# A change to a kernel

A Trainium2 kernel in Tile for eight cores. Each change is traced through the code before it is run; then its result is given, and at the end why.

## The inputs

From the reference program:

~~~python
kernel_name = 'mk_seq_preln_d1_jaxref_r8_61f6dc'
_drawn_inputs = setup_float32
def setup_float32(seed: int=0):
    np.random.seed(seed)
    _w = jnp.asarray
    def _L0_attn_setup():
        import jax, jax.numpy as jnp
        import numpy as np
        N_HEADS = 16
        HEAD_DIM = 64
        ROPE_THETA = 10000.0
        EPS = 1e-06
        def _rmsnorm(x, w):
            rms = jnp.sqrt(jnp.mean(jnp.square(x), axis=-1, keepdims=True) + EPS)
            return x / rms * w
        def _rope(x, cos, sin):
            x1, x2 = jnp.split(x, 2, axis=-1)
            return jnp.concatenate([x1 * cos - x2 * sin, x1 * sin + x2 * cos], axis=-1)
        key = jax.random.key(0)
        ks = jax.random.split(key, 3)
        B, T, C = (2, 256, 128)
        x = jax.random.normal(ks[0], (B, T, C), dtype=jnp.float32)
        wqkv = jax.random.normal(ks[1], (3 * N_HEADS * HEAD_DIM, C), dtype=jnp.float32) * C ** (-0.5)
        wo = jax.random.normal(ks[2], (C, N_HEADS * HEAD_DIM), dtype=jnp.float32) * (N_HEADS * HEAD_DIM) ** (-0.5)
        q_norm_w = jnp.ones((HEAD_DIM,), dtype=jnp.float32)
        k_norm_w = jnp.ones((HEAD_DIM,), dtype=jnp.float32)
        return {'x': x, 'wqkv': wqkv, 'wo': wo, 'q_norm_w': q_norm_w, 'k_norm_w': k_norm_w}
    _L0_attn_in = _L0_attn_setup()
    def _L0_ffn_setup():
        import math
        import jax, jax.numpy as jnp
        import numpy as np
        NUM_EXPERTS = 16
        TOP_K = 2
        CAPACITY_FACTOR = 1.25
        key = jax.random.key(0)
        k1, k2, k3, k4 = jax.random.split(key, 4)
        d, dff, E = (128, 512, NUM_EXPERTS)
        x = jax.random.normal(k1, (4, 256, d), dtype=jnp.float32)
        router_w = jax.random.normal(k2, (E, d), dtype=jnp.float32) * d ** (-0.5)
        router_b = jnp.zeros((E,), dtype=jnp.float32)
        w1 = jax.random.normal(k3, (E, d, dff), dtype=jnp.float32) * 0.02
        b1 = jnp.zeros((E, dff), dtype=jnp.float32)
        w2 = jax.random.normal(k4, (E, dff, d), dtype=jnp.float32) * 0.02
        b2 = jnp.zeros((E, d), dtype=jnp.float32)
        return {'x': x, 'router_w': router_w, 'router_b': router_b, 'w1': w1, 'b1': b1, 'w2': w2, 'b2': b2}
    _L0_ffn_in = _L0_ffn_setup()
    _d = {'L0_attn_x': _L0_attn_in['x'], 'L0_attn_wqkv': _L0_attn_in['wqkv'], 'L0_attn_wo': _L0_attn_in['wo'], 'L0_attn_q_norm_w': _L0_attn_in['q_norm_w'], 'L0_attn_k_norm_w': _L0_attn_in['k_norm_w'], 'L0_ffn_router_w': _L0_ffn_in['router_w'], 'L0_ffn_router_b': _L0_ffn_in['router_b'], 'L0_ffn_w1': _L0_ffn_in['w1'], 'L0_ffn_b1': _L0_ffn_in['b1'], 'L0_ffn_w2': _L0_ffn_in['w2'], 'L0_ffn_b2': _L0_ffn_in['b2']}
    _x0 = _d['L0_attn_x']
    _d['L0_attn_x'] = jax.random.normal(jax.random.fold_in(jax.random.key(0), 1), (8, 512, 128), dtype=_x0.dtype)
    del _x0
    return _d
def setup_float32(seed=0):
    import zlib
    import numpy as np
    out = dict(_drawn_inputs(seed))
    spreads = {'L0_attn_q_norm_w': (1.0, 0.2),
     'L0_attn_k_norm_w': (1.0, 0.2),
     'L0_ffn_router_b': (0.0, 0.294),
     'L0_ffn_b1': (0.0, 0.455),
     'L0_ffn_b2': (0.0, 0.1)}
    factors = {}
    for name, (base, spread) in spreads.items():
        noise = np.random.default_rng([zlib.crc32(name.encode()), seed]).standard_normal(out[name].shape)
        drawn = base * np.exp(spread * noise) if base else spread * noise
        out[name] = jnp.asarray(drawn.astype(out[name].dtype))
    for name, factor in factors.items():
        out[name] = (out[name] * factor).astype(out[name].dtype)
    return out
def setup_inputs():
    return {k: jnp.asarray(v).astype(jnp.bfloat16) for k, v in setup_float32(0).items()}
~~~

## The kernel

This version passes the check below. Parts that the changes do not touch are left out, as marked.

~~~python
import numpy as np
import ml_dtypes
import concourse.bass as bass
import concourse.tile as tile
from concourse import mybir
BF = mybir.dt.bfloat16
F32 = mybir.dt.float32
I32 = mybir.dt.int32
ALU = mybir.AluOpType
ACTF = mybir.ActivationFunctionType
AX = mybir.AxisListType
T, C, H, D, E, F = 512, 128, 16, 64, 16, 512
NT = T // 128
CAP = 640
LIMIT = 60.0
def input_shard_spec():
    return {"L0_attn_x": (("core_a", "core_b", "hbm"), None, None)}
def _consts():
    p = np.arange(128)
    ident = np.eye(128)
    blk = (p[:, None] // 32 == p[None, :] // 32) / 64.0
    tri = (p[None, :] >= p[:, None]).astype(np.float64)
    su = (p[:, None] < p[None, :]).astype(np.float64)
# ... lines 24 to 38 stand in the diff
    x, wqkv, wo = ins["L0_attn_x"], ins["L0_attn_wqkv"], ins["L0_attn_wo"]
    qw, kw = ins["L0_attn_q_norm_w"], ins["L0_attn_k_norm_w"]
    rw, rb = ins["L0_ffn_router_w"], ins["L0_ffn_router_b"]
    w1, b1, w2, b2 = ins["L0_ffn_w1"], ins["L0_ffn_b1"], ins["L0_ffn_w2"], ins["L0_ffn_b2"]
    out = outs[0]
    cb_d = nc.inline_tensor(_consts(), name="kconst_bf")
    rm_d = nc.inline_tensor(np.tril(np.ones((8, 8), np.float32), -1), name="kconst_rank")
    fc_d = nc.inline_tensor(_fconsts(), name="kconst_f32")
    from contextlib import ExitStack
    ET = mybir.EngineType
    with ExitStack() as st:
        cp = st.enter_context(tc.sbuf_pool(name="const", bufs=1))
        wks = ExitStack()
        wk = wks.enter_context(tc.sbuf_pool(name="work", bufs=2))
        st.enter_context(tc.manual_schedule(engines={ET.PE, ET.Activation, ET.DVE, ET.Pool}))
        ps = ExitStack()
        ps_s = ps.enter_context(tc.psum_pool(name="ps_s", bufs=2))
        ps_o = ps.enter_context(tc.psum_pool(name="ps_o", bufs=1))
        ps_m = ps.enter_context(tc.psum_pool(name="ps_m", bufs=2))
        V, S, P, X = nc.vector, nc.scalar, nc.gpsimd, nc.tensor
        zt = cp.tile([128, 512], BF, name="zt")
        V.memset(zt[:], 0.0)
        def warm(n):
            pw = ps_m.tile([128, 512], F32, name="m")
            for _ in range(n):
                X.matmul(pw[:], zt[:, 0:128], zt[:], start=True, stop=True)
        warm(8)
        xs = cp.tile([128, NT, C], BF, name="xs")
        nc.sync.dma_start(out=xs[:], in_=x.rearrange("b (p j) c -> p (b j) c", j=NT))
        wrow = cp.tile([4, 32], BF, name="wrow")
        S.dma_start(out=wrow[0:2, :], in_=qw.rearrange("(h i) -> h i", h=2))
        S.dma_start(out=wrow[2:4, :], in_=kw.rearrange("(h i) -> h i", h=2))
        S.preload_act_table_set("natural_log_exp_and_others")
        cb = cp.tile([128, 648], BF, name="cb")
        nc.sync.dma_start(out=cb[:], in_=cb_d[:, 0:648])
        wqk = cp.tile([128, 4, 2, 2, C], BF, name="wqk")
        def load_qk(g):
            for n in range(2):
                for h in range(2):
                    src = wqkv[1024 * n + 256 * g:1024 * n + 256 * g + 256, :].rearrange("(j h i) c -> h j i c", j=4, h=2)[h]
                    nc.sync.dma_start(out=wqk[:, g, n, h, :], in_=src)
        load_qk(0)
        cs = cp.tile([128, 1024], BF, name="cs")
        nc.sync.dma_start(out=cs[:], in_=cb_d[:, 648:648 + 1024])
        wvs = cp.tile([128, 8, C], BF, name="wvs")
        nc.sync.dma_start(out=wvs[:], in_=wqkv[2048:3072, :].rearrange("(n p) c -> p n c", p=128))
        for g in range(1, 4):
            load_qk(g)
        wosb = cp.tile([128, 8, 128], BF, name="wosb")
# ... lines 88 to 102 stand in the diff
        w2sb = cp.tile([128, E, 4, C], BF, name="w2sb")
        for q in range(4):
            nc.sync.dma_start(out=w1sb[:, 4 * q:4 * q + 4], in_=w1.rearrange("e d f -> d e f")[:, 4 * q:4 * q + 4])
            nc.sync.dma_start(out=w2sb[:, 4 * q:4 * q + 4], in_=w2.rearrange("e (k p) d -> p e k d", p=128)[:, 4 * q:4 * q + 4])
        ident, blk, tri, su, ones = (cb[:, 128 * i:128 * i + 128] for i in range(5))
        cos, sin = cs[:, 0:512], cs[:, 512:1024]
        pid = nc.gpsimd.partition_id()
        rmask = cp.tile([128, 8], F32, name="rmask")
        nc.gpsimd.dma_start(out=rmask[:], in_=rm_d[bass.ds(pid, 1), :].broadcast_to([128, 8]))
        va = cp.tile([128, NT, H, 65], BF, name="va")
        P.memset(va[:, :, :, 64:65], 1.0)
        st6 = wk.tile([128, NT, 6], F32, name="l1st")
        mv = wk.tile([128, NT, 2], F32, name="l1mv")
        rs = wk.tile([128, NT], F32, name="l1rs")
        for t in range(NT):
            V.bn_stats(out=st6[:, t, :], in_=xs[:, t, :])
        for t in range(NT):
            V.bn_aggr(out=mv[:, t, :], in_=st6[:, t, :])
        S.activation(out=rs[:], in_=mv[:, :, 1], func=ACTF.Ln, bias=1e-5)
        S.activation(out=rs[:], in_=rs[:], func=ACTF.Exp, scale=-0.5)
        wexp = cp.tile([4, 4, 32], BF, name="wexp")
        V.tensor_copy(wexp[:], wrow[:].unsqueeze(1).broadcast_to([4, 4, 32]))
        wf = cp.tile([128, 4], F32, name="wf")
        pr = ps_m.tile([128, 4], F32, name="m")
        X.matmul(pr[:], wexp[:].rearrange("k j i -> k (j i)"), ident[0:4, 0:4], start=True, stop=True)
        xn = cp.tile([128, NT, C], BF, name="xn")
        for t in range(NT):
            (V if t < 3 else P).tensor_scalar(out=xn[:, t, :], in0=xs[:, t, :], scalar1=mv[:, t, 0:1], scalar2=rs[:, t:t + 1], op0=ALU.subtract, op1=ALU.mult)
        S.copy(wf[:], pr[:])
        tab = cp.tile([128, 4, 2, 512], BF, name="tab")
        def table(eng, i):
            tr, hf = ((cos, 0), (sin, 1), (sin, 0), (cos, 1))[i]
            for n in range(2):
                eng.tensor_scalar(out=tab[:, i, n, :], in0=tr, scalar1=wf[:, 2 * n + hf:2 * n + hf + 1], scalar2=0.125 if n == 0 else 1.0, op0=ALU.mult, op1=ALU.mult)
        wqT = cp.tile([128, 4, 2, 2, 128], BF, name="wqT")
        def trans_qk(g, evac):
            pw = ps_m.tile([128, 512], BF, name="m")
            for n in range(4):
                X.transpose(pw[:, 128 * n:128 * n + 128], wqk[:, g, n // 2, n % 2, :], ident)
            evac(wqT[:, g].rearrange("c n h m -> c (n h m)"), pw[:])
        xT = cp.tile([128, T], BF, name="xT")
        pt = ps_m.tile([128, 512], BF, name="m")
        for t in range(NT):
            X.transpose(pt[:, 128 * t:128 * t + 128], xn[:, t, :], ident)
        V.tensor_copy(xT[:].rearrange("c (p j) -> c j p", j=NT), pt[:].rearrange("c (j p) -> c j p", j=NT))
        trans_qk(0, S.copy)
        table(P, 1)
# ... lines 150 to 153 left out
        def trans_v(b, evac):
            pw = ps_m.tile([128, 512], BF, name="m")
            for n in range(4):
                X.transpose(pw[:, 128 * n:128 * n + 128], wvs[:, 4 * b + n, :], ident)
            evac(wvT[:, 512 * b:512 * b + 512], pw[:])
        def v_proj(t, b, evac):
            pv = ps_m.tile([128, 512], F32, name="m")
            X.matmul(pv[:], xT[:, 128 * t:128 * t + 128], wvT[:, 512 * b:512 * b + 512], start=True, stop=True)
            evac(va[:, t, 8 * b:8 * b + 8, 0:64], pv[:].rearrange("p (h d) -> p h d", d=64))
        woT = cp.tile([128, 8, 128], BF, name="woT")
        rwT = cp.tile([128, 16], BF, name="rwT")
        b1T = cp.tile([128, 64], F32, name="b1T")
        def trans_wo(b, evac):
            pw = ps_m.tile([128, 512], BF, name="m")
            for n in range(4):
                X.transpose(pw[:, 128 * n:128 * n + 128], wosb[:, 4 * b + n, :], ident)
            evac(woT[:, 4 * b:4 * b + 4].rearrange("c n e -> c (n e)"), pw[:])
        def trans_small():
            pr = ps_m.tile([128, 16], BF, name="m")
            X.transpose(pr[:], rwsb[:], ident[0:16, 0:16])
            V.tensor_copy(rwT[:], pr[:])
            pr = ps_m.tile([128, 64], BF, name="m")
            X.transpose(pr[:], b1sb[:], ident[0:64, 0:64])
            V.tensor_copy(b1T[:], pr[:])
        oT = cp.tile([128, 8, T], BF, name="oT")
# ... lines 179 to 181 left out
        G = [dict() for _ in range(4)]
        def proj(g, hf, evq, evk):
            d = G[g]
            qkx = d["qk%d" % hf] = wk.tile([128, 2, 512], BF, name="qk%d" % hf)
            for n, ev in enumerate((evq, evk)):
                pq = ps_m.tile([128, 512], F32, name="m")
                X.matmul(pq[:], wqT[:, g, n, hf, :], xT[:], start=True, stop=True)
                ev(qkx[:, n, :], pq[:])
# ... lines 190 to 193 left out
        def rope(g):
# ... lines 195 to 197 left out
            P.tensor_mul(tb[:], B[:], tab[:, 1])
# ... lines 199 to 206 left out
        def ln(g, n):
# ... lines 208 to 210 left out
            S.activation(out=d["ln"][:, n, :], in_=d["p%d" % n][:], func=ACTF.Ln, bias=1e-6)
        def rstd(g):
            d = G[g]
            d["rr"] = wk.tile([128, 2, 512], BF, name="rr")
            S.activation(out=d["rr"][:], in_=d["ln"][:], func=ACTF.Exp, scale=-0.5)
# ... lines 216 to 219 left out
        def fin_b(g, eng):
            ta, tb, td, te = G[g]["t"]
            eng.tensor_sub(ta[:], ta[:], tb[:])
# ... lines 223 to 227 left out
        def scores(g, j):
# ... lines 229 to 232 left out
            w = T - 128 * j
            sp = [ps_s.tile([128, 2, 512], F32, name="s") for _ in range(2)]
            for hf, R in enumerate((RBa, RAa)):
                for h in range(4):
                    b = 32 * h
                    X.matmul(sp[h // 2][:, h % 2, 0:w], R[b:b + 32, g, 1, 128 * j:128 * j + 128], R[b:b + 32, g, 0, 128 * j:T], start=hf == 0, stop=hf == 1, tile_position=(b, 0))
            for hp in range(2):
                S.activation(out=pT[:, 2 * hp:2 * hp + 2, offs[j]:offs[j] + w], in_=sp[hp][:, :, 0:w], func=ACTF.Exp)
        def sel(g, j):
            v = G[g]["pT"][:, :, offs[j]:offs[j] + 128]
            P.affine_select(out=v, in_=v, pattern=[[0, 4], [1, 128]], compare_op=ALU.is_ge, fill=0.0, base=0, channel_multiplier=-1)
# ... lines 244 to 254 left out
        def norm(g, ip):
# ... lines 256 to 259 left out
            V.tensor_mul(d["ob"][:, 2 * ip:2 * ip + 2], pov[:, :, :, 0:64], rd[:].unsqueeze(3).broadcast_to([128, 2, 4, 64]))
        def pvt(g, ip, last=False):
            d = G[g]
            pt = ps_m.tile([128, 2, 256], BF, name="m")
            for i in range(2):
                for n in range(2):
                    X.transpose(pt[:, n, 128 * i:128 * i + 128], d["ob"][:, 2 * ip + i, 2 * n:2 * n + 2, :].rearrange("p h d -> p (h d)"), ident)
            V.tensor_copy(oT[:, 2 * g:2 * g + 2, 256 * ip:256 * ip + 256], pt[:])
        vc, sc = V.tensor_copy, S.copy
        def proj2(g, hf, pool, nm, evac):
# ... lines 270 to 274 left out
            evac(qkx[:], pq[:])
        def v_pair(t, b, evac):
# ... lines 277 to 279 left out
            evac(va[:, t:t + 2, 8 * b:8 * b + 8, 0:64], pv[:].rearrange("p t (h d) -> p t h d", d=64))
        d = G[0]
        proj2(0, 0, ps_s, "s", sc)
        proj2(0, 1, ps_s, "s", vc)
        trans_qk(1, sc)
        square(0, 0)
        d["sq1"] = wk.tile([128, 2, 512], BF, name="sq1")
        S.activation(out=d["sq1"][:], in_=d["qk1"][:], func=ACTF.Square)
        rope(0)
        warm(3)
        trans_v(0, sc)
# ... lines 291 to 298 left out
        proj2(1, 0, ps_o, "o", sc)
        proj(1, 1, sc, sc)
        square(1, 0)
        square(1, 1)
        trans_qk(2, sc)
        warm(6)
        def wo_part(lo, hi, px, stop=False):
            for t in range(NT):
                for n in range(lo, hi):
                    X.matmul(px[:, t, :], oT[:, n, t:T:NT], woT[:, n, :], start=n == 0 and t == 0, stop=stop and t == NT - 1 and n == hi - 1)
        am = cp.tile([4, 1], BF, name="am")
        V.tensor_reduce(out=am[:], in_=wrow[:], op=ALU.max, axis=AX.X, apply_absolute_value=True)
        pam = ps_m.tile([1, 4], F32, name="m")
        X.matmul(pam[:], am[:], ident[0:4, 0:4], start=True, stop=True)
# ... lines 313 to 315 left out
        V.reduce_max(out=bq[:], in_=amx[:].rearrange("o (n h) -> o n h", n=2), axis=AX.X)
# ... lines 317 to 319 left out
        V.tensor_scalar(out=flag[:], in0=bd2[:], scalar1=LIMIT / 8.0, scalar2=None, op0=ALU.is_gt)
        px = None
        for g in range(4):
            n, m, p = g + 1, g + 2, g - 1
            scores(g, 0)
            if n < 4:
# ... lines 326 to 330 left out
                fin_b(n, P)
# ... lines 332 to 338 left out
            else:
                v_pair(0, 0, sc)
            if g == 3:
                trans_small()
                unsafe = nc.values_load(flag[:], engines=(ET.PE, ET.Activation, ET.DVE, ET.Pool, ET.SP), min_val=0, max_val=1)
# ... lines 344 to 354 left out
            else:
                v_pair(2, 0, sc)
            if g == 1:
                trans_qk(3, vc)
            scores(g, 2)
            if m < 4:
                proj(m, 0, sc, vc)
# ... lines 362 to 366 left out
            if g == 1:
                trans_v(1, sc)
            if g == 2:
                v_proj(0, 1, sc)
                v_proj(1, 1, vc)
                trans_wo(0, sc)
            if g == 3:
# ... lines 374 to 377 left out
                px = ps_m.tile([128, NT, C], F32, name="m")
# ... lines 379 to 381 left out
            if m < 4:
                proj(m, 1, sc, vc)
                square(m, 1)
            if g == 2:
                v_proj(2, 1, sc)
                v_proj(3, 1, vc)
                trans_wo(1, sc)
# ... lines 389 to 397 left out
        x2 = cp.tile([128, NT, C], F32, name="x2")
        st6 = wk.tile([128, NT, 6], F32, name="l2st")
        mv = wk.tile([128, NT, 2], F32, name="l2mv")
        rs = wk.tile([128, NT], F32, name="l2rs")
# ... lines 402 to 404 left out
        with tc.If(unsafe > 0, preferred_fallthrough_block=False):
            fM = fk.tile([128, 896], F32, name="fM")
            P.memset(fM[:], 0.0)
            P.affine_select(out=fM[:], in_=fM[:], pattern=[[-1, 896]], compare_op=ALU.is_ge, fill=-1e30, base=384, channel_multiplier=1)
            with tc.For_i(0, 4, 1) as gi:
                Rg = fk.tile([128, 2, 2, 512], BF, name="fR")
                V.tensor_copy(Rg[:, 0], RAa[:, bass.ds(gi, 1)].rearrange("p g n t -> p (g n) t"))
                V.tensor_copy(Rg[:, 1], RBa[:, bass.ds(gi, 1)].rearrange("p g n t -> p (g n) t"))
                vg = fk.tile([128, NT, 4, 65], BF, name="fv")
                for j in range(NT):
                    V.tensor_copy(vg[:, j], va[:, j, bass.ds(gi * 4, 4), :])
                fob = fk.tile([128, 4, 4, 64], BF, name="ob")
                with tc.For_i(0, 4, 1) as qi:
                    Rq = fk.tile([128, 2, 128], BF, name="fq")
                    V.tensor_copy(Rq[:], Rg[:, :, 0, bass.ds(qi * 128, 128)])
                    for h in range(4):
# ... lines 421 to 425 left out
                        V.tensor_add(sb[:], sp[:, 0, :], fM[:, bass.ds(384 - qi * 128, 512)])
                        nm = fk.tile([128, 1], F32, name="fm")
                        V.reduce_max(out=nm[:], in_=sb[:], axis=AX.X)
                        V.tensor_scalar(out=nm[:], in0=nm[:], scalar1=-1.0, scalar2=None, op0=ALU.mult)
                        pb_ = fk.tile([128, 512], BF, name="fp")
                        S.activation(out=pb_[:], in_=sb[:], func=ACTF.Exp, bias=nm[:])
                        ptp = ps_o.tile([128, 512], BF, name="o")
                        for j in range(NT):
                            X.transpose(ptp[:, 128 * j:128 * j + 128], pb_[:, 128 * j:128 * j + 128], ident)
# ... lines 435 to 441 left out
                        V.tensor_scalar(out=fob[:, bass.ds(qi, 1), h].rearrange("p q d -> p (q d)"), in0=po[:, 0, 0:64], scalar1=rd[:], scalar2=None, op0=ALU.mult)
                for ip in range(2):
                    pt = ps_o.tile([128, 2, 256], BF, name="o")
                    for i in range(2):
                        for n in range(2):
                            X.transpose(pt[:, n, 128 * i:128 * i + 128], fob[:, 2 * ip + i, 2 * n:2 * n + 2, :].rearrange("p h d -> p (h d)"), ident)
                    V.tensor_copy(oT[:, bass.ds(gi * 2, 2), 256 * ip:256 * ip + 256], pt[:])
            wo_part(0, 8, px, True)
        fks.close()
        V.tensor_add(x2[:], px[:], xs[:])
        for t in range(NT):
            V.bn_stats(out=st6[:, t, :], in_=x2[:, t, :])
        for t in range(NT):
            V.bn_aggr(out=mv[:, t, :], in_=st6[:, t, :])
        S.activation(out=rs[:], in_=mv[:, :, 1], func=ACTF.Ln, bias=1e-5)
        S.activation(out=rs[:], in_=rs[:], func=ACTF.Exp, scale=-0.5)
        S.preload_act_table_set("gelu_and_others")
        warm(7)
        xc = cp.tile([128, NT, C], F32, name="xc")
        xh = cp.tile([128, NT, C], BF, name="xh")
        xl = cp.tile([128, NT, C], BF, name="xl")
        V.tensor_sub(xc[:], x2[:], mv[:, :, 0:1].broadcast_to([128, NT, C]))
# ... lines 464 to 476 stand in the diff
        hp = st.enter_context(tc.sbuf_pool(name="hp", bufs=2))
        ps_h = st.enter_context(tc.psum_pool(name="ps_h", bufs=3))
# ... lines 479 to 485 stand in the diff
            ph = ps_h.tile([128, 512], F32, name="h")
            X.matmul(ph[:], w1sb[:, e, 128 * k:128 * k + 128], x2T[:], start=True, stop=True)
            S.activation(out=HT[e][:, k, :], in_=ph[:], func=ACTF.Gelu, bias=b1T[:, 4 * e + k:4 * e + k + 1])
        def down(e, t):
            if t == 0:
# ... lines 491 to 608 stand in the diff
            V.reduce_sum(out=off[:], in_=cm[:].rearrange("p r e -> p e r"), axis=AX.X)
            gpos = mp.tile([128, NT, E], F32, name="gpos")
            V.tensor_add(gpos[:], pos[:], off[:].unsqueeze(1).broadcast_to([128, NT, E]))
            V.scalar_tensor_tensor(out=gt[:], in0=gpos[:], scalar=float(CAP), in1=pm[:], op0=ALU.is_lt, op1=ALU.mult)
            ks = mp.tile([128, NT], F32, name="ks")
            V.reduce_sum(out=ks[:], in_=gt[:], axis=AX.X)
            V.scalar_tensor_tensor(out=ks[:], in0=den[:], scalar=1e-9, in1=ks[:], op0=ALU.mult, op1=ALU.add)
            V.reciprocal(ks[:], ks[:])
            V.tensor_mul(gt[:], gt[:], ks[:].unsqueeze(2).broadcast_to([128, NT, E]))
            V.tensor_copy(gtb[:], gt[:])
        def bias2():
            gT = mp.tile([16, T], BF, name="gT")
            pg = ps_r.tile([16, T], BF, name="r")
            for t in range(NT):
                X.transpose(pg[:, 128 * t:128 * t + 128], gtb[:, t, :], ident)
            V.tensor_copy(gT[:], pg[:])
            for t in range(NT):
# ... lines 626 to 733 stand in the diff
                for k in range(4):
                    X.matmul(ph[:, k, :], w1sb[:, bass.ds(ev, 1), 128 * k:128 * k + 128].rearrange("p e f -> p (e f)"), xob[:], start=True, stop=True)
                Ho = mp.tile([128, 4, 128], BF, name="Ho")
                for k in range(4):
                    S.activation(out=Ho[:, k, :], in_=ph[:, k, :], func=ACTF.Gelu, bias=bc[:, k:k + 1])
                py = ps_y.tile([128, C], F32, name="y")
                for k in range(4):
                    X.matmul(py[:], Ho[:, k, :], w2sb[:, bass.ds(ev, 1), k, :].rearrange("p e c -> p (e c)"), start=k == 0, stop=k == 3)
                Yo = mp.tile([128, C], BF, name="Yo")
                V.tensor_scalar(out=Yo[:], in0=py[:], scalar1=xo[:, 128:129], scalar2=None, op0=ALU.mult)
                pa = ps_h.tile([128, NT, C], F32, name="h")
                for t in range(NT):
                    X.matmul(pa[:, t, :], GTo[:, 128 * t:128 * t + 128], Yo[:], start=True, stop=True)
                V.tensor_add(acc[:], acc[:], pa[:])
        V.tensor_add(ob_[:], acc[:], pcm[:])
        every = mp.tile([128, 8, NT * C], BF, name="every")
        with tc.collective(replica_groups=[list(range(8))], shared_outs=[every[:]], sems=1) as cc:
            (recv,) = cc.sems
            inc = cc.remote_dma_broadcast_einops(every[:], ob_[:].rearrange("p t c -> p (t c)"), remote_sem=recv, repeat="R p f -> S p R f")
            cc.wait_inc(recv, inc, acquire=[every[:]])
# ... lines 754 to 756 left out
~~~

## The check

Each version is built for the chip and then run in the instruction-level simulator with its race detector on. The run must end, and the outputs must be finite and agree with the reference within bounds. A version can fail by a data race, a semaphore race, a deadlock, NaN or inf, wrong values, a read of memory that it has not written, or a refusal by the build. The simulator fills memory that was never written with NaN and refuses most reads of bytes that still belong to an earlier tile. Tile gives a tile its slot at its first write; tiles of one tag take their slots in the order in which the code first writes them, while other ready work may be reordered; a deadlock over slots is found when the kernel is built.

## Change 1, to the kernel above

~~~diff
--- before.py
+++ after.py
@@ -24,15 +24,19 @@
     ones = np.ones((128, 128))
     ind = (p[:, None] // 32 == np.arange(4)[None, :]) / 64.0
     pad = np.zeros((128, 4))
-    io = np.broadcast_to(1.0 + p[None, :], (128, 128))
+    io = np.broadcast_to(np.repeat(np.where(p < BS, 1.0 + p, -5.0), 4)[None, :], (128, 512))
     inv = 1.0 / 10000.0 ** (np.arange(0, 64, 2, dtype=np.float32) / 64)
     fr = np.arange(T, dtype=np.float32)[None, :] * inv[p % 32][:, None]
     allc = np.concatenate([ident, blk, tri, su, ones, ind, pad, np.cos(fr), np.sin(fr), io], 1)
     return allc.astype(ml_dtypes.bfloat16)
-ND, NOV = 3, 7
+ND = 2
+BS = 128
+NI = 2
+NTH = 512 // BS - 1
+NOV = 1024 // (BS + 1)
 def _fconsts():
     p = np.arange(128)
-    thr = np.where(p[:, None] < ND, 1e9, np.array([[128.0, 256.0, 384.0]]))
+    thr = np.where(p[:, None] < ND, 1e9, BS * np.arange(1.0, NTH + 1)[None, :])
     return np.concatenate([thr, np.broadcast_to(np.arange(NOV)[None, :], (128, NOV)), p[:, None]], 1).astype(np.float32)
 def kernel(tc: tile.TileContext, ins: dict, outs: list) -> None:
     nc = tc.nc
@@ -88,15 +92,15 @@
         nc.sync.dma_start(out=wosb[:], in_=wo.rearrange("c (n e) -> c n e", e=128))
         b1sb = cp.tile([64, 128], BF, name="b1sb")
         nc.sync.dma_start(out=b1sb[:], in_=b1.rearrange("e (k f) -> (e k) f", f=128))
-        fc = cp.tile([128, 4 + NOV], F32, name="fc")
+        fc = cp.tile([128, NTH + NOV + 1], F32, name="fc")
         nc.sync.dma_start(out=fc[:], in_=fc_d[:, :])
-        io = cp.tile([128, 128], BF, name="io")
-        nc.sync.dma_start(out=io[:], in_=cb_d[:, 1672:1800])
-        thr3, i7, icol = fc[:, 0:3], fc[:, 3:3 + NOV], fc[:, 3 + NOV:4 + NOV]
+        io = cp.tile([128, 512], BF, name="io")
+        nc.sync.dma_start(out=io[:], in_=cb_d[:, 1672:2184])
+        thr, iov, icol = fc[:, 0:NTH], fc[:, NTH:NTH + NOV], fc[:, NTH + NOV:NTH + NOV + 1]
         rwsb = cp.tile([16, C], BF, name="rwsb")
         nc.sync.dma_start(out=rwsb[:], in_=rw[:, :])
-        rbs = cp.tile([1, E], BF, name="rbs")
-        nc.sync.dma_start(out=rbs[:], in_=rb.rearrange("(o e) -> o e", o=1))
+        rbs = cp.tile([128, E], BF, name="rbs")
+        nc.sync.dma_start(out=rbs[:], in_=rb.rearrange("(o e) -> o e", o=1).broadcast_to([128, E]))
         b2sb = cp.tile([16, 128], BF, name="b2sb")
         nc.sync.dma_start(out=b2sb[:], in_=b2[:, :])
         w1sb = cp.tile([128, E, F], BF, name="w1sb")
@@ -464,13 +468,13 @@
         rsb = rs[:].unsqueeze(2).broadcast_to([128, NT, C])
         for u in (0, 2):
             V.tensor_mul(xh[:, u:u + 2], xc[:, u:u + 2], rsb[:, u:u + 2])
-        P.tensor_mul(xc[:], xc[:], rsb)
+        for t in range(NT):
+            V.scalar_tensor_tensor(out=xl[:, t], in0=xc[:, t], scalar=rs[:, t:t + 1], in1=xh[:, t], op0=ALU.mult, op1=ALU.subtract)
         x2T = cp.tile([128, T], BF, name="x2T")
         pt = ps_m.tile([128, 512], BF, name="m")
         for t in range(NT):
             X.transpose(pt[:, 128 * t:128 * t + 128], xh[:, t, :], ident)
         S.copy(x2T[:], pt[:])
-        V.tensor_sub(xl[:], xc[:], xh[:])
         ps.close()
         wks.close()
         mp = st.enter_context(tc.sbuf_pool(name="moe", bufs=1))
@@ -479,7 +483,8 @@
         ps_y = st.enter_context(tc.psum_pool(name="ps_y", bufs=2))
         ps_r = st.enter_context(tc.psum_pool(name="ps_r", bufs=2))
         ps_c = st.enter_context(tc.psum_pool(name="ps_c", bufs=1))
-        HT, PY = {}, {}
+        vc, sc = V.tensor_copy, S.copy
+        HT, PY, YD = {}, {}, {}
         def up(e, k):
             if k == 0:
                 HT[e] = hp.tile([128, 4, T], BF, name="hT")
@@ -491,118 +496,133 @@
                 PY[e] = ps_y.tile([128, NT, C], F32, name="y")
             for k in range(4):
                 X.matmul(PY[e][:, t, :], HT[e][:, k, 128 * t:128 * t + 128], w2sb[:, e, k, :], start=k == 0, stop=k == 3)
+        def dense_out(e, evac):
+            YD[e] = mp.tile([128, NT, C], F32, name="yD%d" % e)
+            evac(YD[e][:], PY[e][:])
         acc = mp.tile([128, NT, C], F32, name="acc")
         gt = mp.tile([128, NT, E], F32, name="gt")
         def accum(e):
             for t in range(NT):
-                V.scalar_tensor_tensor(out=acc[:, t, :], in0=PY[e][:, t, :], scalar=gt[:, t, e:e + 1], in1=(acc if e else x2)[:, t, :], op0=ALU.mult, op1=ALU.add)
+                P.scalar_tensor_tensor(out=acc[:, t, :], in0=YD[e][:, t, :], scalar=gt[:, t, e:e + 1], in1=(acc if e else x2)[:, t, :], op0=ALU.mult, op1=ALU.add)
+        NM = E - ND
+        NBLK = NM + NI
+        SP = mp.tile([128, NBLK, 128, NT], BF, name="SP")
+        GT = mp.tile([128, NBLK, T], BF, name="GT")
+        xg = mp.tile([128, NBLK, 128], BF, name="xg")
+        gs = mp.tile([128, NBLK], F32, name="gs")
+        YB = mp.tile([128, NBLK, C], BF, name="YB")
+        slot = mp.tile([128, E, NT], BF, name="slot")
+        slo = mp.tile([128, NI, NT], BF, name="slo")
+        gco = mp.tile([128, NI, NT], BF, name="gco")
+        bco = mp.tile([128, NI, 4], F32, name="bco")
+        gtb = mp.tile([128, NT, E], BF, name="gtb")
+        HB, EV = {}, {}
+        iot = io[:].rearrange("p (s t) -> p s t", t=NT)
+        def sbuild(i, eng):
+            s_ = slot[:, ND + i, :] if i < NM else slo[:, i - NM, :]
+            eng.tensor_tensor(out=SP[:, i], in0=iot, in1=s_.unsqueeze(1).broadcast_to([128, 128, NT]), op=ALU.is_equal)
+        def gather(i, evac):
+            pg = ps_r.tile([128, 128], F32, name="r")
+            for t in range(NT):
+                X.matmul(pg[:], xh[:, t, :], SP[:, i, :, t], start=t == 0, stop=t == NT - 1)
+            evac(xg[:, i], pg[:])
+        def sup(i):
+            e = ND + i
+            ph = ps_h.tile([128, 4, 128], F32, name="h")
+            HB[i] = hp.tile([128, 4, 128], BF, name="hB")
+            for k in range(4):
+                w = w1sb[:, e, 128 * k:128 * k + 128] if i < NM else w1sb[:, bass.ds(EV[i - NM], 1), 128 * k:128 * k + 128].rearrange("p e f -> p (e f)")
+                X.matmul(ph[:, k, :], w, xg[:, i, :], start=True, stop=True)
+            for k in range(4):
+                b_ = b1T[:, 4 * e + k:4 * e + k + 1] if i < NM else bco[:, i - NM, k:k + 1]
+                S.activation(out=HB[i][:, k, :], in_=ph[:, k, :], func=ACTF.Gelu, bias=b_)
+        def sdown(i, evac):
+            py = ps_y.tile([128, C], F32, name="y")
+            for k in range(4):
+                w = w2sb[:, ND + i, k, :] if i < NM else w2sb[:, bass.ds(EV[i - NM], 1), k, :].rearrange("p e c -> p (e c)")
+                X.matmul(py[:], HB[i][:, k, :], w, start=k == 0, stop=k == 3)
+            evac(YB[:, i], py[:])
+        def slot_gates(lo, hi):
+            pg = ps_r.tile([128, NBLK], F32, name="r")
+            for i in range(lo, hi):
+                for t in range(NT):
+                    g_ = gtb[:, t, ND + i:ND + i + 1] if i < NM else gco[:, i - NM, t:t + 1]
+                    X.matmul(pg[:, i:i + 1], SP[:, i, :, t], g_, start=t == 0, stop=t == NT - 1)
+            V.tensor_copy(gs[:, lo:hi], pg[:, lo:hi])
+        def tr(i, act):
+            pt = ps_r.tile([128, T], BF, name="r")
+            for t in range(NT):
+                X.transpose(pt[:, 128 * t:128 * t + 128], SP[:, i, :, t], ident)
+            if act:
+                S.activation(out=GT[:, i], in_=pt[:], func=ACTF.Copy, scale=gs[:, i:i + 1])
+            else:
+                V.tensor_scalar(out=GT[:, i], in0=pt[:], scalar1=gs[:, i:i + 1], scalar2=None, op0=ALU.mult)
+        pcm = ps_c.tile([128, NT, C], F32, name="c")
+        def comb(i):
+            for t in range(NT):
+                X.matmul(pcm[:, t, :], GT[:, i, 128 * t:128 * t + 128], YB[:, i], start=False, stop=i == NBLK - 1 and t == NT - 1)
         for k in range(3):
             up(0, k)
+        pl = ps_r.tile([128, NT, E], F32, name="r")
+        for t in range(NT):
+            X.matmul(pl[:, t, :], x2T[:, 128 * t:128 * t + 128], rwT[:], start=t == 0, stop=False)
         xlT = mp.tile([128, T], BF, name="xlT")
         pt = ps_r.tile([128, 512], BF, name="r")
         for t in range(NT):
             X.transpose(pt[:, 128 * t:128 * t + 128], xl[:, t, :], ident)
         V.tensor_copy(xlT[:], pt[:])
         up(0, 3)
-        up(1, 0)
-        pl = ps_r.tile([128, NT, E], F32, name="r")
-        for t in range(NT):
-            X.matmul(pl[:, t, :], ones[0:1, :], rbs[:], start=True, stop=False)
-            X.matmul(pl[:, t, :], x2T[:, 128 * t:128 * t + 128], rwT[:], start=False, stop=False)
-            X.matmul(pl[:, t, :], xlT[:, 128 * t:128 * t + 128], rwT[:], start=False, stop=True)
+        for t in range(NT):
+            X.matmul(pl[:, t, :], xlT[:, 128 * t:128 * t + 128], rwT[:], start=False, stop=t == NT - 1)
         lg = mp.tile([128, NT, E], F32, name="lg")
-        V.tensor_copy(lg[:], pl[:])
+        V.tensor_add(lg[:], pl[:], rbs[:].unsqueeze(1).broadcast_to([128, NT, E]))
         m8 = mp.tile([128, NT, 8], F32, name="m8")
         for t in range(NT):
             V.max(out=m8[:, t, :], in_=lg[:, t, :])
         mask = mp.tile([128, NT, E], BF, name="mask")
         V.tensor_tensor(out=mask[:], in0=lg[:], in1=m8[:, :, 1:2].broadcast_to([128, NT, E]), op=ALU.is_ge)
-        pre = mp.tile([128, NT + 1, E], BF, name="pre")
+        tot = mp.tile([128, E], BF, name="tot")
+        with nc.allow_low_precision("counts up to 4"):
+            V.reduce_sum(out=tot[:], in_=mask[:].rearrange("p t e -> p e t"), axis=AX.X)
+        up(1, 0)
+        up(1, 1)
+        pc = ps_r.tile([128, 2, E], F32, name="r")
+        X.matmul(pc[:, 0, :], su, tot[:], start=True, stop=True)
+        X.matmul(pc[:, 1, :], ones, tot[:], start=True, stop=True)
+        pre = mp.tile([128, NT, E], BF, name="pre")
         P.memset(pre[:, 0, :], 0.0)
-        for t in range(NT):
-            V.tensor_add(pre[:, t + 1, :], pre[:, t, :], mask[:, t, :])
-        up(1, 1)
-        down(0, 0)
-        pc = ps_r.tile([128, 2, E], F32, name="r")
-        X.matmul(pc[:, 0, :], su, pre[:, NT, :], start=True, stop=True)
-        X.matmul(pc[:, 1, :], ones, pre[:, NT, :], start=True, stop=True)
+        P.tensor_copy(pre[:, 1, :], mask[:, 0, :])
+        V.tensor_add(pre[:, 2, :], mask[:, 0, :], mask[:, 1, :])
+        V.tensor_sub(pre[:, 3, :], tot[:], mask[:, 3, :])
         pos = mp.tile([128, NT, E], F32, name="pos")
-        V.tensor_tensor(out=pos[:], in0=pre[:, 0:NT], in1=pc[:, 0:1, :].broadcast_to([128, NT, E]), op=ALU.add)
-        slot = mp.tile([128, NT, E], BF, name="slot")
-        V.scalar_tensor_tensor(out=slot[:], in0=pos[:], scalar=1.0, in1=mask[:], op0=ALU.add, op1=ALU.mult)
-        SP = mp.tile([128, E, NT, 128], BF, name="SP")
-        def sbuild(e):
-            V.tensor_tensor(out=SP[:, e], in0=io[:].unsqueeze(1).broadcast_to([128, NT, 128]), in1=slot[:, :, e:e + 1].broadcast_to([128, NT, 128]), op=ALU.is_equal)
+        V.tensor_tensor(out=pos[:], in0=pre[:], in1=pc[:, 0:1, :].broadcast_to([128, NT, E]), op=ALU.add)
+        V.scalar_tensor_tensor(out=slot[:].rearrange("p e t -> p t e"), in0=pos[:], scalar=1.0, in1=mask[:], op0=ALU.add, op1=ALU.mult)
+        sbuild(0, V)
         cnt = mp.tile([128, E], F32, name="cnt")
         V.tensor_copy(cnt[:], pc[:, 1, :])
-        sbuild(ND)
-        sbuild(ND + 1)
-        up(1, 2)
-        down(0, 1)
-        up(1, 3)
-        down(0, 2)
         lsh = mp.tile([128, NT, E], F32, name="lsh")
         ms = mp.tile([128, NT], F32, name="ms")
         V.tensor_add(ms[:], m8[:, :, 0], m8[:, :, 1])
         V.scalar_tensor_tensor(out=lsh[:], in0=ms[:].unsqueeze(2).broadcast_to([128, NT, E]), scalar=-0.5, in1=lg[:], op0=ALU.mult, op1=ALU.add)
-        th = mp.tile([128, NT, E], F32, name="th")
         call = mp.tile([128, 8, E], F32, name="call")
         with tc.collective(replica_groups=[list(range(8))], shared_outs=[call[:]], sems=1) as cc:
             (recv,) = cc.sems
             inc = cc.remote_dma_broadcast_einops(call[:], cnt[:], remote_sem=recv, repeat="R p f -> S p R f")
             cc.wait_inc(recv, inc, acquire=[call[:]])
-        up(2, 0)
+        down(0, 0)
+        up(1, 2)
+        down(0, 1)
+        down(0, 2)
+        up(1, 3)
         down(0, 3)
+        th = mp.tile([128, NT, E], F32, name="th")
         S.activation(out=th[:], in_=lsh[:], func=ACTF.Tanh)
-        up(2, 1)
-        down(1, 0)
-        up(2, 2)
-        down(1, 1)
-        up(2, 3)
-        down(1, 2)
-        xg = mp.tile([128, E, 128], BF, name="xg")
-        GT = mp.tile([128, E, T], BF, name="GT")
-        gs = mp.tile([128, E], F32, name="gs")
-        gtb = mp.tile([128, NT, E], BF, name="gtb")
-        HB, YB = {}, {}
-        def gather(lo, hi, evac):
-            pg = ps_r.tile([128, 4, 128], F32, name="r")
-            for t in range(NT):
-                X.matmul(pg[:, 0:hi - lo, :], xh[:, t, :], SP[:, lo:hi, t, :], start=t == 0, stop=t == NT - 1)
-            evac(xg[:, lo:hi], pg[:, 0:hi - lo])
-        def tr(e, evac):
-            pt = ps_r.tile([128, T], BF, name="r")
-            for t in range(NT):
-                X.transpose(pt[:, 128 * t:128 * t + 128], SP[:, e, t, :], ident)
-            evac(GT[:, e], pt[:])
-        def slot_gates(lo, hi):
-            pg = ps_r.tile([128, E], F32, name="r")
-            for e in range(lo, hi):
-                for t in range(NT):
-                    X.matmul(pg[:, e:e + 1], SP[:, e, t, :], gtb[:, t, e:e + 1], start=t == 0, stop=t == NT - 1)
-            V.tensor_copy(gs[:, lo:hi], pg[:, lo:hi])
-        def sup(e):
-            ph = ps_h.tile([128, 4, 128], F32, name="h")
-            HB[e] = hp.tile([128, 4, 128], BF, name="hB")
-            for k in range(4):
-                X.matmul(ph[:, k, :], w1sb[:, e, 128 * k:128 * k + 128], xg[:, e, :], start=True, stop=True)
-            for k in range(4):
-                S.activation(out=HB[e][:, k, :], in_=ph[:, k, :], func=ACTF.Gelu, bias=b1T[:, 4 * e + k:4 * e + k + 1])
-        def sdown(e):
-            py = ps_y.tile([128, C], F32, name="y")
-            for k in range(4):
-                X.matmul(py[:], HB[e][:, k, :], w2sb[:, e, k, :], start=k == 0, stop=k == 3)
-            YB[e] = hp.tile([128, C], BF, name="yB")
-            V.tensor_scalar(out=YB[e][:], in0=py[:], scalar1=gs[:, e:e + 1], scalar2=None, op0=ALU.mult)
-        pcm = ps_c.tile([128, NT, C], F32, name="c")
-        def comb(e):
-            for t in range(NT):
-                X.matmul(pcm[:, t, :], GT[:, e, 128 * t:128 * t + 128], YB[e][:], start=False, stop=e == E - 1 and t == NT - 1)
-        def gates():
-            pm = mp.tile([128, NT, E], F32, name="pm")
-            den = mp.tile([128, NT], F32, name="den")
+        pm = mp.tile([128, NT, E], F32, name="pm")
+        den = mp.tile([128, NT], F32, name="den")
+        def gates_a():
             V.scalar_tensor_tensor(out=pm[:], in0=th[:], scalar=1.0, in1=mask[:], op0=ALU.add, op1=ALU.mult)
             V.reduce_sum(out=den[:], in_=pm[:], axis=AX.X)
+        def gates_b():
             cm = mp.tile([128, 8, E], F32, name="cm")
             V.tensor_mul(cm[:], call[:], rmask[:].unsqueeze(2).broadcast_to([128, 8, E]))
             off = mp.tile([128, E], F32, name="off")
@@ -626,108 +646,136 @@
                 X.matmul(pcm[:, t, :], gT[:, 128 * t:128 * t + 128], b2sb[:], start=t == 0, stop=False)
         eid = mp.tile([1, NOV + 1], I32, name="eid")
         base = mp.tile([128, NOV], F32, name="base")
-        def overflow_list():
+        nov = mp.tile([16, 1], BF, name="nov")
+        os_ = mp.tile([16, 2], F32, name="os_")
+        selT = mp.tile([16, NOV], BF, name="selT")
+        def further_a():
             po1 = ps_r.tile([16, 1], F32, name="r")
-            X.matmul(po1[:], pre[:, NT, :], ones[:, 0:1], start=True, stop=True)
-            cT = mp.tile([16, 1], F32, name="cT")
-            V.tensor_copy(cT[:], po1[:])
-            n3 = mp.tile([16, 3], F32, name="n3")
-            V.tensor_tensor(out=n3[:], in0=cT[:].broadcast_to([16, 3]), in1=thr3[0:16], op=ALU.is_gt)
-            nov = mp.tile([16, 1], BF, name="nov")
-            with nc.allow_low_precision("counts up to 3"):
+            X.matmul(po1[:], tot[:], ones[:, 0:1], start=True, stop=True)
+            n3 = mp.tile([16, NTH], F32, name="n3")
+            V.tensor_tensor(out=n3[:], in0=po1[:].broadcast_to([16, NTH]), in1=thr[0:16], op=ALU.is_gt)
+            with nc.allow_low_precision("small counts"):
                 V.reduce_sum(out=nov[:], in_=n3[:], axis=AX.X)
+        def further_b():
             po2 = ps_r.tile([16, 2], F32, name="r")
             X.matmul(po2[:, 0:1], su[0:16, 0:16], nov[:], start=True, stop=True)
             X.matmul(po2[:, 1:2], su[0:16, 0:16], nov[:], start=True, stop=False)
             X.matmul(po2[:, 1:2], ident[0:16, 0:16], nov[:], start=False, stop=True)
-            os_ = mp.tile([16, 2], F32, name="os_")
             V.tensor_copy(os_[:], po2[:])
             ge = mp.tile([16, NOV], F32, name="ge")
-            V.tensor_scalar(out=ge[:], in0=i7[0:16], scalar1=os_[:, 0:1], scalar2=None, op0=ALU.is_ge)
-            selT = mp.tile([16, NOV], BF, name="selT")
-            V.scalar_tensor_tensor(out=selT[:], in0=i7[0:16], scalar=os_[:, 1:2], in1=ge[:], op0=ALU.is_lt, op1=ALU.mult)
+            V.tensor_scalar(out=ge[:], in0=iov[0:16], scalar1=os_[:, 0:1], scalar2=None, op0=ALU.is_ge)
+            V.scalar_tensor_tensor(out=selT[:], in0=iov[0:16], scalar=os_[:, 1:2], in1=ge[:], op0=ALU.is_lt, op1=ALU.mult)
+        def further_c():
             ef = mp.tile([16, 2], BF, name="ef")
             V.tensor_copy(ef[:, 0:1], icol[0:16])
             V.tensor_scalar(out=ef[:, 1:2], in0=os_[:, 0:1], scalar1=-1.0, scalar2=1.0, op0=ALU.mult, op1=ALU.add)
             fb = mp.tile([16, 128], BF, name="fb")
             V.tensor_copy(fb[:], ef[:, 1:2].broadcast_to([16, 128]))
-            po3 = ps_r.tile([128, 2, 8], F32, name="r")
+            po3 = ps_r.tile([128, 2, NOV + 1], F32, name="r")
             X.matmul(po3[0:1, 0, 0:NOV], ef[:, 0:1], selT[:], start=True, stop=True)
             X.matmul(po3[0:1, 0, NOV:NOV + 1], ones[0:16, 0:1], nov[:], start=True, stop=True)
             X.matmul(po3[:, 1, 0:NOV], fb[:], selT[:], start=True, stop=True)
             V.tensor_copy(eid[:], po3[0:1, 0, :])
-            V.tensor_tensor(out=base[:], in0=po3[:, 1, 0:NOV], in1=i7, op=ALU.add)
-            V.tensor_scalar(out=base[:], in0=base[:], scalar1=128.0, scalar2=None, op0=ALU.mult)
-        vc, sc = V.tensor_copy, S.copy
-        gather(ND, ND + 2, vc)
-        for e in range(ND + 2, ND + 6):
-            sbuild(e)
-        sup(ND)
+            V.tensor_tensor(out=base[:], in0=po3[:, 1, 0:NOV], in1=iov, op=ALU.add)
+            V.tensor_scalar(out=base[:], in0=base[:], scalar1=float(BS), scalar2=None, op0=ALU.mult)
+        def pick(sl, gc, bc, bs, ev):
+            mk = hp.tile([128, NT], F32, name="mk")
+            V.scalar_tensor_tensor(out=mk[:], in0=pos[:, :, bass.ds(ev, 1)].rearrange("p t e -> p (t e)"), scalar=1.0, in1=mask[:, :, bass.ds(ev, 1)].rearrange("p t e -> p (t e)"), op0=ALU.add, op1=ALU.mult)
+            V.tensor_scalar(out=sl, in0=mk[:], scalar1=bs, scalar2=None, op0=ALU.subtract)
+            V.tensor_copy(gc, gt[:, :, bass.ds(ev, 1)].rearrange("p t e -> p (t e)"))
+            V.tensor_copy(bc, b1T[:, bass.ds(ev * 4, 4)])
+        def further_d():
+            for b in range(NI):
+                EV[b] = nc.values_load(eid[:, b:b + 1], engines=(ET.PE, ET.DVE), min_val=0, max_val=E - 1)
+                pick(slo[:, b], gco[:, b], bco[:, b], base[:, b:b + 1], EV[b])
+        DS, TC_ = {}, {}
+        sbuild(1, V)
+        gather(0, vc)
+        gates_a()
+        down(1, 0)
+        down(1, 1)
+        sup(0)
+        gather(1, vc)
+        down(1, 2)
         down(1, 3)
-        sup(ND + 1)
-        gather(ND + 2, ND + 6, sc)
-        gates()
-        tr(ND, sc)
+        dense_out(0, sc)
+        sbuild(2, V)
+        sbuild(3, P)
+        dense_out(1, vc)
+        sup(1)
+        gather(2, vc)
+        sdown(0, vc)
+        sbuild(4, V)
+        sbuild(5, P)
+        sup(2)
+        gather(3, vc)
+        sdown(1, vc)
+        gates_b()
         accum(0)
-        for t in range(NT):
-            down(2, t)
+        sup(3)
+        gather(4, vc)
+        sdown(2, vc)
         bias2()
-        slot_gates(ND, ND + 6)
-        accum(1)
-        accum(2)
-        for i, e in enumerate(range(ND, E)):
-            if e == ND + 2:
-                for u in range(ND + 6, ND + 10):
-                    sbuild(u)
-            if e == ND + 4:
-                gather(ND + 6, ND + 10, vc)
-                slot_gates(ND + 6, ND + 10)
-                for u in range(ND + 10, E):
-                    sbuild(u)
-            if e == ND + 6:
-                gather(ND + 10, E, vc)
-                slot_gates(ND + 10, E)
-                overflow_list()
-                nov_r = nc.values_load(eid[:, NOV:NOV + 1], engines=(ET.PE, ET.Activation, ET.DVE, ET.Pool, ET.SP), min_val=0, max_val=NOV)
-            if e + 1 < E:
-                tr(e + 1, sc if i % 2 else vc)
-            sdown(e)
-            if e + 2 < E:
-                sup(e + 2)
-            if e > ND:
-                comb(e - 1)
-        comb(E - 1)
+        slot_gates(0, 4)
+        further_a()
+        sbuild(6, V)
+        sbuild(7, P)
+        nt = 0
+        for i in range(4, NBLK + 1):
+            if i < NBLK:
+                sup(i)
+            if i == 4:
+                further_b()
+            if i == 5:
+                further_c()
+            if i == 6:
+                further_d()
+                accum(1)
+            if i + 4 < NBLK:
+                sbuild(i + 4, P if i % 3 == 2 else V)
+            if i + 1 < NBLK:
+                gather(i + 1, vc)
+            if i in (5, 8, 11):
+                slot_gates(i - 1, i + 2)
+            if i == 14:
+                slot_gates(i - 1, NBLK)
+            sdown(i - 1, vc)
+            for _ in range(2 if i % 3 == 0 else 1):
+                if nt < i - 1:
+                    tr(nt, nt % 2)
+                    if nt:
+                        comb(nt - 1)
+                    nt += 1
+        while nt < NBLK:
+            tr(nt, nt % 2)
+            comb(nt - 1)
+            nt += 1
+        nov_r = nc.values_load(eid[:, NOV:NOV + 1], engines=(ET.PE, ET.Activation, ET.DVE, ET.Pool, ET.SP), min_val=0, max_val=NOV)
+        comb(NBLK - 1)
         ob_ = mp.tile([128, NT, C], BF, name="ob_")
-        with tc.If(nov_r > 0, preferred_fallthrough_block=False):
-            with tc.For_i(0, nov_r, 1) as b:
+        with tc.If(nov_r > NI, preferred_fallthrough_block=False):
+            with tc.For_i(NI, nov_r, 1) as b:
                 ev = nc.values_load(eid[:, bass.ds(b, 1)], engines=(ET.PE, ET.DVE), min_val=0, max_val=E - 1)
-                sl = mp.tile([128, NT], F32, name="sl")
-                V.tensor_copy(sl[:], pos[:, :, bass.ds(ev, 1)].rearrange("p t e -> p (t e)"))
-                mk = mp.tile([128, NT], F32, name="mk")
-                V.tensor_copy(mk[:], mask[:, :, bass.ds(ev, 1)].rearrange("p t e -> p (t e)"))
-                V.scalar_tensor_tensor(out=sl[:], in0=sl[:], scalar=1.0, in1=mk[:], op0=ALU.add, op1=ALU.mult)
+                sl = mp.tile([128, NT], BF, name="sl")
+                gc = mp.tile([128, NT], BF, name="gc")
+                bc = mp.tile([128, 4], F32, name="bc")
                 bs = mp.tile([128, 1], F32, name="bs")
                 V.tensor_copy(bs[:], base[:, bass.ds(b, 1)])
-                V.tensor_scalar(out=sl[:], in0=sl[:], scalar1=bs[:], scalar2=None, op0=ALU.subtract)
-                gc = mp.tile([128, NT], BF, name="gc")
-                V.tensor_copy(gc[:], gt[:, :, bass.ds(ev, 1)].rearrange("p t e -> p (t e)"))
-                bc = mp.tile([128, 4], F32, name="bc")
-                V.tensor_copy(bc[:], b1T[:, bass.ds(ev * 4, 4)])
-                So = mp.tile([128, NT, 128], BF, name="So")
-                for t in range(NT):
-                    V.tensor_scalar(out=So[:, t, :], in0=io[:], scalar1=sl[:, t:t + 1], scalar2=None, op0=ALU.is_equal)
+                pick(sl[:], gc[:], bc[:], bs[:], ev)
+                So = mp.tile([128, 128, NT], BF, name="So")
+                V.tensor_tensor(out=So[:], in0=iot, in1=sl[:].unsqueeze(1).broadcast_to([128, 128, NT]), op=ALU.is_equal)
                 pg = ps_r.tile([128, 132], F32, name="r")
                 for t in range(NT):
-                    X.matmul(pg[:, 0:128], xh[:, t, :], So[:, t, :], start=t == 0, stop=t == NT - 1)
+                    X.matmul(pg[:, 0:128], xh[:, t, :], So[:, :, t], start=t == 0, stop=t == NT - 1)
                 for t in range(NT):
-                    X.matmul(pg[:, 128:129], So[:, t, :], gc[:, t:t + 1], start=t == 0, stop=t == NT - 1)
+                    X.matmul(pg[:, 128:129], So[:, :, t], gc[:, t:t + 1], start=t == 0, stop=t == NT - 1)
                 xo = mp.tile([128, 129], F32, name="xo")
                 V.tensor_copy(xo[:], pg[:, 0:129])
                 xob = mp.tile([128, 128], BF, name="xob")
                 V.tensor_copy(xob[:], xo[:, 0:128])
                 pt = ps_r.tile([128, T], BF, name="r")
                 for t in range(NT):
-                    X.transpose(pt[:, 128 * t:128 * t + 128], So[:, t, :], ident)
+                    X.transpose(pt[:, 128 * t:128 * t + 128], So[:, :, t], ident)
                 GTo = mp.tile([128, T], BF, name="GTo")
                 S.copy(GTo[:], pt[:])
                 ph = ps_h.tile([128, 4, 128], F32, name="h")
~~~

### Trace

1. Hunks in order.
 - `_consts`: `io` becomes 512 wide. `ND` goes 3→2. New `BS=128`, `NI=2`, `NTH=3`, `NOV=1024//129=7`.
 - Loads: `fc` is `[128,11]`, `io` reads columns 1672:2184, and `rbs` is broadcast to 128 partitions.
 - Norm: `xl` comes from one DVE op per t; the Pool multiply is gone.
 - MoE: `SP` is laid out `[128,16,128,NT]`, slots before t. `YB`, `YD`, `slo`, `gco`, `bco` are new or reshaped. The gate moves from `YB` to `GT`. `accum` moves to Pool. Router bias leaves PE for `V.tensor_add`. Two further blocks run inline, and the loop starts at `NI`.

2. Constants. The widths 128·5+4+4 = 648, +512+512 = 1672, +512 = 2184 match the slice. `np.repeat(...,4)` viewed as `"p (s t) -> p s t"` gives 1+s for every t. `fc` columns are 3 thr, 7 iov and 1 icol, as `_fconsts` concatenates them. The index row agrees with its constant.

3. `xl`. `xl = xc*rs - xh` reads `xc` unscaled. The removed `P.tensor_mul(xc[:], xc[:], rsb)` was the only rescaling, so the value is as before. `xh` is written earlier on the same engine, and Tile places the wait.

4. `pl`. Four t regions share one bank, 256 bytes per partition. `start=t == 0` clears the written bits of the bank once, over four quadrants; t=1..3 then overwrite where bits are clear, as the Trainium skill's PSUM page states. Between the batches the transposes go to `pt`, the other `ps_r` slot, and `up(0,3)` to `ps_h`. The second batch adds. `lg` then adds `rbs`: one PSUM input and one SBUF input. Every partition of `rbs` is written by the broadcast load.

5. Prefix counts. `pre` rows are 0, m0, m0+m1 and tot−m3 = m0+m1+m2, exact in bf16. `su@tot` plus `pre` gives `pos`. Slots above 256 may round in bf16 but stay above 128 and match nothing in `iot`.

6. Do gate and transpose agree on the axis? `slot_gates` gives `gs[slot, i]`. `tr` writes `SP[:, i, :, t]` transposed, so partition = slot, and scales by `gs[:, i:i+1]`, per partition. The product with unscaled `YB` in `comb` is the same sum as before. In `slot_gates` each `start` clears bits but leaves earlier columns' data, and each column finishes before the next opens.

7. Loop by hand.
 - Before it: sbuild 0..7, gather 0..4, sup 0..3, sdown 0..2, gates 0..3.
 - i=4: sup(4) takes the `hB` slot freed by sdown(2); sbuild(8), gather(5), sdown(3), tr(0).
 - i=5: gather(6), gates 4..6, tr(1), comb(0).
 - i=6: further_d writes `slo`, then accum(1), sbuild(10), tr 2 and 3.
 - i=8: gates 7..9, tr(5). i=9: tr 6 and 7.
 - i=10: sbuild(14), which reads `slo` written at i=6. i=11: sbuild(15), gates 10..12, tr(9).
 - i=12: tr(10) only, since 11<11 fails. i=14: gates 13..15, tr(12). i=15: tr(13). i=16: sdown(15), tr(14).
 - The while does tr(15) and comb(14); then comb(15) carries the stop.
 Every gs column and `YB` block precedes its reader.

8. Slots. PSUM is 3+2+2+1 = 8 banks. `PY[0]` and `PY[1]` fill `ps_y`; `sdown(0)` follows both `dense_out` calls. `ps_r` tiles are each evacuated within their helper, except those outside the helpers, such as `pl` and `pc`, which have readers right after. Could Pool hang? accum(0) waits for `gt` from `gates_b`, which stands earlier in DVE order and needs only `call`. No cycle appears.

9. Operands. Pool reads only `YD`, `gt`, `x2`, `acc`, `SP`, `io`, `slot`: all SBUF, so the PSUM ban on that engine is respected by `evac(YD[e][:], PY[e][:])`. Strided matmul operands step 4 elements along the free axis. `activation` Copy takes an SBUF pointer scale. `EV` is loaded on PE and DVE and used on just those; ACT reads static `bco`.

10. Capacity of the list. Any block beyond the first in an expert needs more than 128·k tokens of 1024 assignments, so at most 7 exist. `base` for a listed block is `128*(1 - os0 + b)`, at least 128, and unmasked tokens give −base, which matches nothing.

11. What does an inline block do when the list is shorter than two? Then column b of `selT` is zero, `eid` is 0, and `base = 128*b`. `pick` takes expert 0's slots. For b=0 with an empty list, base is 0 and `slo` = (pos+1)·mask, so expert 0's first 128 tokens are gathered and added again beside `accum(0)`. For b=1 with one listed block, base is 128, so only expert 0's tokens beyond 128 would match. No printed line masks this; the old loop ran only to `nov_r`.

12. How likely is that on this data? Mean load is 64 of 512 per expert. Bias spread 0.294 over logits of spread about 1 pushes a count past 128 near bias +0.57. One heavily favoured expert would be favoured on all eight cores, since the bias is shared, giving at least one listed block everywhere; then block b=1 is harmless unless expert 0 exceeds 128. If a core has none, up to 128 of its tokens get a second expert-0 term, roughly 0.07 rms against outputs near 1. The drawn biases cannot be evaluated on paper.

13. Tail. `For_i(NI, nov_r)` under `nov_r > NI` skips the inlined blocks. `sl` is bf16 and `So` uses the slot-first layout in gather, gate and transpose alike. DVE's read of `acc` after Pool's accum(1) is a tracked dependency.

14. Weighing. Ordering, banks, slots and operands all close. The one open risk is step 11, a data-dependent wrong value needing a core with no further block, or one block with an overfull expert 0. The riskiest new access is `SP` 14 and 15 from `slo`, whose bytes are written by `pick(slo[:, b], ...)` at i=6. The forecast leans to a pass, with wrong values as the alternative.

Verdict before the run: it passes the check (chance of passing: 66 in 100).

### Result

The version was refused by the build.

~~~text
AssertionError: tensor_tensor on nc.gpsimd: is_equal with in0 dt.bfloat16, in1 dt.bfloat16 and out dt.bfloat16 has no Pool-engine datapath: with a floating-point out the Pool engine runs only pow, or add, subtract and mult on floating-point inputs (neuron-cc: NCC_IBIR766 "the Pool engine only supports pow/add/subtract/mult for float TensorTensor", or NCC_IXCG966 / NCC_IXCG083 when in0 is a 32- or 64-bit integer); use nc.vector.tensor_tensor
~~~

## Trying a fix

The message refuses a `tensor_tensor` with `is_equal` on nc.gpsimd: in0, in1 and out are all bfloat16, and with a floating-point out the Pool engine runs only pow, add, subtract and mult. The change gave `sbuild` an engine argument. Its in0 is `iot`, a view of the BF tile `io`, its in1 is `slot` or `slo`, and its out is `SP`, all BF. `sbuild(3, P)` is the first call that passes Pool; `sbuild(5, P)`, `sbuild(7, P)` and the loop's `P if i % 3 == 2 else V` (blocks 9, 12 and 15) repeat the slip. Step 9 checked only where Pool's operands lie. This repair puts the comparison on an engine whose `tensor_tensor` has it. Passing V at these four lines keeps the layout, the order and Pool's `accum`; no Pool arithmetic listed gives the 0/1 mask in one operation.

~~~diff
--- before.py
+++ after.py
@@ -701,5 +701,5 @@
         dense_out(0, sc)
         sbuild(2, V)
-        sbuild(3, P)
+        sbuild(3, V)
         dense_out(1, vc)
         sup(1)
@@ -707,5 +707,5 @@
         sdown(0, vc)
         sbuild(4, V)
-        sbuild(5, P)
+        sbuild(5, V)
         sup(2)
         gather(3, vc)
@@ -720,5 +720,5 @@
         further_a()
         sbuild(6, V)
-        sbuild(7, P)
+        sbuild(7, V)
         nt = 0
         for i in range(4, NBLK + 1):
@@ -733,5 +733,5 @@
                 accum(1)
             if i + 4 < NBLK:
-                sbuild(i + 4, P if i % 3 == 2 else V)
+                sbuild(i + 4, V)
             if i + 1 < NBLK:
                 gather(i + 1, vc)
~~~

All 16 `sbuild` calls now use the form that `sbuild(2, V)` already used. They need only `io` and `slot` or `slo`, written earlier in DVE order, so no wait cycle and no added space follow. Two risks stay hidden behind the first refusal: `accum` puts a `scalar_tensor_tensor` on Pool, which the build may also refuse, and the inline blocks of step 11 may add expert 0 twice on a core with a short list. A pass is somewhat less than even. Chance of passing: 48 in 100.

The patched version was refused by the build.

~~~text
ValueError: I-1462: Engine Pool is invalid for TensorScalarPtr instruction. Must be DVE. A scalar_tensor_tensor runs only on the Vector engine (DVE), and the compiler refuses the program. Use nc.vector.scalar_tensor_tensor
~~~

### A second try, on top of the first

The run shows the first fault gone and another that it hid. The message says that Pool is invalid for TensorScalarPtr and that a `scalar_tensor_tensor` runs only on DVE. The change moved `accum` from V to `P.scalar_tensor_tensor`, and `accum(0)` and `accum(1)` are the only printed users of that form on Pool. Pool has mult and add separately, so multiplying `YD` by the broadcast gate column and then adding it keeps the change's Pool accumulation. The refusal also left step 11 untested: for a block that the list lacks, the `selT` column is zero and `base` is `128*b`, so expert 0 can be gathered again. Lowering the selected term by 8 and adding 8 afterwards leaves listed bases alone and lifts the unlisted ones to at least 1024, above every slot number.

~~~diff
--- before.py
+++ after.py
@@ -503,6 +503,6 @@
         gt = mp.tile([128, NT, E], F32, name="gt")
         def accum(e):
-            for t in range(NT):
-                P.scalar_tensor_tensor(out=acc[:, t, :], in0=YD[e][:, t, :], scalar=gt[:, t, e:e + 1], in1=(acc if e else x2)[:, t, :], op0=ALU.mult, op1=ALU.add)
+            P.tensor_mul(YD[e][:], YD[e][:], gt[:, :, e:e + 1].broadcast_to([128, NT, C]))
+            P.tensor_add(acc[:], YD[e][:], (acc if e else x2)[:])
         NM = E - ND
         NBLK = NM + NI
@@ -669,5 +669,5 @@
             ef = mp.tile([16, 2], BF, name="ef")
             V.tensor_copy(ef[:, 0:1], icol[0:16])
-            V.tensor_scalar(out=ef[:, 1:2], in0=os_[:, 0:1], scalar1=-1.0, scalar2=1.0, op0=ALU.mult, op1=ALU.add)
+            V.tensor_scalar(out=ef[:, 1:2], in0=os_[:, 0:1], scalar1=-1.0, scalar2=-7.0, op0=ALU.mult, op1=ALU.add)
             fb = mp.tile([16, 128], BF, name="fb")
             V.tensor_copy(fb[:], ef[:, 1:2].broadcast_to([16, 128]))
@@ -678,5 +678,5 @@
             V.tensor_copy(eid[:], po3[0:1, 0, :])
             V.tensor_tensor(out=base[:], in0=po3[:, 1, 0:NOV], in1=iov, op=ALU.add)
-            V.tensor_scalar(out=base[:], in0=base[:], scalar1=float(BS), scalar2=None, op0=ALU.mult)
+            V.tensor_scalar(out=base[:], in0=base[:], scalar1=8.0, scalar2=float(BS), op0=ALU.add, op1=ALU.mult)
         def pick(sl, gc, bc, bs, ev):
             mk = hp.tile([128, NT], F32, name="mk")
~~~

The kernel before the change already ran an fp32 `P.tensor_mul` with a broadcast operand, and add is on Pool's list. All operands lie in SBUF, and `YD` has no reader after `accum`. With 8, the values in `ef` are integers from -14 to -7, exact in bf16, and 512 minus 1024 stays negative, so an unlisted block matches nothing. No tile is added. What may remain is another refusal by the build, or an SBUF total or race not yet reached. Chance of passing: 72 in 100.

The patched version passed the check.

The run confirms that the build accepts the `sbuild` comparisons on V and the split `accum`, and that outputs agree in the simulator; the patched version was not run on a chip. The patch cures both refusals. It gives up Pool's share of the mask builds, blocks 3, 5, 7, 9, 12 and 15, but keeps Pool's accumulation. The two lines that shift `base`, the `ef` line and the `base` multiply, were never run apart, so no run shows that the inputs need them. The first try says that `io` is written earlier in DVE order; it is loaded by a DMA on `nc.sync`, and only `slot` and `slo` are written by DVE.

## Why change 1 failed

Two builder rules decide this case, and both come from the messages. With a floating-point output, Pool's `tensor_tensor` has no equality compare. A `scalar_tensor_tensor` has no Pool form at all, whatever its arithmetic. Before the change, V protected both: the compare that filled `SP` was `V.tensor_tensor`, and `accum` was `V.scalar_tensor_tensor`.

On a chip. The build refuses this version, so no program exists and nothing reaches a chip.

The trace in hindsight. Step 9 went wrong. It wrote "Pool reads only `YD`, `gt`, `x2`, `acc`, `SP`, `io`, `slot`: all SBUF" and stopped at memory. That the operations exist on Pool was assumed. The printed Pool compute calls before the change are memset, affine_select, tensor_scalar, tensor_mul and tensor_sub, with neither a compare through tensor_tensor nor a scalar_tensor_tensor. That comparison would have raised both questions.

Step 9 also lists `SP` as read by Pool, while `sbuild` writes it. Its "only" leaves out other SBUF tiles, among them `mask`, read by `P.tensor_copy(pre[:, 1, :], mask[:, 0, :])`, and `slo`, read by the Pool `sbuild(15)` at i=11.

Step 14 carried the gap into the verdict: "operands all close" and "The one open risk is step 11" are false, since both Pool forms were open too.

Step 11's suspicion was sound in the code: no printed line masks an unlisted inline block. The patched version does not have that fault, since it moves such a block's `base` out of range. Whether the test data would have exposed it was not run.

Step 12 misjudges that fault in two places. `_fconsts` sets the threshold of experts 0 and 1 to 1e9, so a heavily favoured expert gives a listed block only if it is neither of these. With an empty list both inline blocks fall on expert 0, with `base` 0 and 128, so up to 256 tokens could get the second term, not 128.

Step 8's "needs only `call`" is too narrow: `gates_b` also reads `rmask`, `pos`, `pm` and `den`. All of these are produced earlier, so its finding of no cycle stands.

Step 10's "at least 128" is stated for listed blocks and is right for them; step 11 supplies the other case.

To carry over. When a change moves elementwise work to Pool, by name or through an engine argument, check the instruction form, the ALU operation and the dtypes as well as the operands' memory. As the message puts it, with a floating-point output a tensor_tensor there may only be pow, or add, subtract or mult on floating-point inputs. Any other operation in such a tensor_tensor, a compare among them, and any scalar_tensor_tensor are refused there even with every operand in SBUF.
